# A change to a kernel

A Trainium2 kernel in Tile. Each change is traced through the code before it is run; then its result is given, and at the end why.

## The inputs

From the reference program:

~~~python
kernel_name = 'mk_decoder_postln_d1_seqx_r4_1e8efe'
~~~

The reference program's inputs, by name, type and shape:

~~~text
x: float32 [16, 112, 1024]
ctx_4096: float32 [16, 375, 1024]
L0_attn_w_gate: float32 [2752, 1024]
L0_attn_w_up: float32 [2752, 1024]
L0_attn_w_down: float32 [1024, 2752]
L0_xattn_Wq: float32 [1024, 1024]
L0_xattn_Wk: float32 [1024, 256]
L0_xattn_Wv: float32 [1024, 256]
L0_xattn_Wo: float32 [1024, 1024]
L0_ffn_qweight: int32 [1024, 128]
L0_ffn_qscale: float32 [8, 1024]
L0_ffn_qzeros: int32 [8, 1024]
~~~

## The kernel

This version passes the check below. Parts that the changes do not touch are left out, as marked.

~~~python
from collections import deque
from contextlib import ExitStack, contextmanager
import concourse.bass as bass
import concourse.tile as tile
from concourse import mybir
from concourse.bass import ds, ts
from concourse.masks import make_identity
from concourse._compat import with_exitstack
F32 = mybir.dt.float32
BF16 = mybir.dt.bfloat16
I32 = mybir.dt.int32
U16 = mybir.dt.uint16
U8 = mybir.dt.uint8
I8 = mybir.dt.int8
AF = mybir.ActivationFunctionType
ALU = mybir.AluOpType
AX = mybir.AxisListType
PSUM = bass.MemoryType.PSUM
DRAM = bass.MemoryType.DRAM
P = 128
B, S, D = 16, 112, 1024
NT = B * S
TT = NT // P
KC = D // P
FF = 2752
TOPK = FF // 2
SK = 375
Q = 32
NKQ = -(-SK // Q)
SKP = NKQ * Q
NKP = -(-SK // P)
NH, NKV, HD = 32, 8, 32
REP = NH // NKV
KVD = NKV * HD
GB = 2
GT = GB * S
NG = 8
EPS = 1e-5
SCALE = HD ** (-0.5)
GATE_CHUNKS = [(0, 464), (464, 464), (928, 456), (1384, 456), (1840, 456), (2296, 456)]
FH = FF // 2
H_CHUNKS = [(h * FH + o, w) for h in range(2) for o, w in ((0, 512), (512, 512), (1024, 352))]
UPASS = 4
UW = FH // UPASS
KH = KC // 2
HK = -(-FH // P)
FULL, REST = FH // P, FH % P
NV = 928
NA = FF - NV
SOFT = 5
LAG = 5
EARLY = 1
UNPACK = 4
PIECES = 4
def layer_norm(nc, pool, y, out, negh):
    norm_apply(nc, y, out, *norm_stats(nc, pool, y, negh))
def norm_stats(nc, pool, y, negh):
    st = pool.tile([P, 2, 6], F32, tag="ln_st", name="ln_st")
    for i in range(2):
        nc.vector.bn_stats(st[:, i, :], y[:, ts(i, D // 2)])
    return norm_of(nc, pool, st, negh)
def norm_of(nc, pool, st, negh):
    mv = pool.tile([P, 2], F32, tag="ln_mv", name="ln_mv")
    rstd = pool.tile([P, 1], F32, tag="ln_rstd", name="ln_rstd")
    nc.vector.bn_aggr(mv, st.rearrange("p a b -> p (a b)"))
    nc.vector.tensor_scalar(rstd, mv[:, 1:2], EPS, None, ALU.add)
    nc.gpsimd.tensor_tensor(rstd, rstd, negh, ALU.pow)
    return mv[:, 0:1], rstd
def norm_apply(nc, y, out, mean, rstd):
    nc.vector.tensor_scalar(out, y, mean, rstd, ALU.subtract, ALU.mult)
@contextmanager
def as_written(nc, tc):
    block = nc.cur_bb.bb
    first = len(block.instructions)
    yield
    last = {}
    for ins in block.instructions[first:]:
        if ins.engine in last:
            tc.add_manual_dep(
# ... lines 80 to 84 left out
def gates_up_keys(
    nc, tc, ident, xT, wg, wu, ctxT, wk, wv, s_d, m_d, u_d, xs_d, hT_d, k_d, v_d, down, left,
    ps_g, ps_t
):
    search_ctx, io_ctx, w_ctx = (ExitStack() for _ in range(3))
    lo = left.enter_context(tc.tile_pool(name="g_lo", bufs=1, side="left"))
    work = search_ctx.enter_context(tc.tile_pool(name="g_work", bufs=1, side="left"))
    rows = search_ctx.enter_context(tc.tile_pool(name="g_rows", bufs=3, side="left"))
    small = search_ctx.enter_context(tc.tile_pool(name="g_small", bufs=3, side="left"))
    io = io_ctx.enter_context(tc.tile_pool(name="g_io", bufs=2, side="right"))
    wpool = w_ctx.enter_context(tc.tile_pool(name="g_w", bufs=1, side="right"))
    one = work.tile([P, 1], I32, tag="one", name="one")
    nc.vector.memset(one, 1)
    unit = work.tile([P, 1], BF16, tag="unit", name="unit")
    nc.vector.memset(unit, 1.0)
    wg_sb = wpool.tile([P, KC, FF], F32, tag="wg", name="wg_sb")
    def room(pool, tag, name, size, *shape, bufs=1):
        a = pool.tile([P, size], F32, tag=tag, name=name, bufs=bufs)
        n = 1
        for d in shape:
            n *= d
        a = a[:, :n]
        if len(shape) == 2:
            return a.rearrange("p (a b) -> p a b", b=shape[1])
        if len(shape) == 3:
            return a.rearrange("p (a b c) -> p a b c", b=shape[1], c=shape[2])
        return a
    xts, acts = {}, {}
    def load_x(t):
        xts[t] = room(io, "e", f"xT_{t}", 4 * KH * P, KC, P, bufs=2)
        nc.sync.dma_start(xts[t], xT[t])
    def sums_of_x(j):
        a, b = xts.pop(2 * j), xts[2 * j + 1]
        s = []
        for x, y, op in (
            (b[:, :KH], b[:, KH:], ALU.add), (0, a[:, :KH], ALU.subtract),
            (a[:, :KH], b[:, :KH], ALU.subtract), (a[:, KH:], 1, ALU.subtract),
        ):
            i = len(s)
            s.append(room(io, "s", f"xs_{j}_{i}", 512, KH, P, bufs=5))
            x, y = (s[z] if isinstance(z, int) else z for z in (x, y))
            nc.gpsimd.tensor_tensor(s[i], x, y, op)
            nc.gpsimd.dma_start(xs_d[j][:, i], s[i])
    def gate_chunk(t, c):
        off, w = GATE_CHUNKS[c]
        if c == t % 2 and t + 1 < TT:
            load_x(t + 1)
        if c == 2 and t + 1 == TT:
            load_first(0)
        if c == 2 and t == 2:
            load_weights(0)
        if c == 2 and t == 6:
            sum_weights(0)
        pg = ps_g.tile([P, 512], F32, tag="pg", name=f"pg_{t}_{c}")
        for kc in range(KC):
            nc.tensor.matmul(
                pg[:, :w], xts[t][:, kc, :], wg_sb[:, kc, ds(off, w)],
                start=(kc == 0), stop=(kc == KC - 1),
            )
        if c == 0 and t % 2:
            sums_of_x(t // 2)
        def evacuate():
            s = io.tile([P, 512], F32, tag="s", name=f"s_{t}_{c}", bufs=5)
            nc.scalar.activation(s[:, :w], pg[:, :w], AF.Sigmoid)
            nc.vector.tensor_mul(s[:, :w], s[:, :w], pg[:, :w])
            nc.gpsimd.dma_start(s_d[t][:, ds(off, w)], s[:, :w])
        return evacuate
    stores = deque()
    def store_later(to, a):
        stores.append((to, a))
    def issue(keep):
        while len(stores) > keep:
            nc.sync.dma_start(*stores.popleft())
    pairs = TT // 2
    n_up = UPASS * pairs
    w_up, first, rest, live = {}, {}, {}, {}
    def load_weights(p):
        if p % 2:
            u = room(upool[0], "w0", f"u0_{p}", 3 * KH * UW, 3, KH, UW)
            v = room(upool[0], "w1", f"u1_{p}", 4 * KH * UW, 4, KH, UW)
        else:
            u = room(lo, "lo0", f"u0_{p}", 5120, 3, KH, UW)
            v = room(lo, "lo1", f"u1_{p}", 5632, 4, KH, UW)
        for to, k, h in ((u[:, 0], 0, 0), (u[:, 2], 0, 1), (v[:, 0], 1, 0), (v[:, 1], 1, 1)):
            nc.sync.dma_start(to, wu[:, ts(k, KH), ds(h * FH + p * UW, UW)])
        w_up[p] = u, v
    def sum_weights(p):
        u, v = w_up[p]
        b11, t1, b12, b21, b22, t2, t4 = (
            z.rearrange("p k n -> p (k n)")
            for z in (u[:, 0], u[:, 1], u[:, 2], v[:, 0], v[:, 1], v[:, 2], v[:, 3])
        )
        for to, x, y in ((t1, b12, b11), (t2, b22, t1), (b12, b22, b12), (t4, b21, t2)):
            nc.gpsimd.tensor_tensor(to, x, y, ALU.subtract)
    def load_first(i):
        j = i % pairs
        a = first[i] = room(io, "e", f"xe_{i}", 4 * KH * P, 4, KH * P, bufs=2)
        nc.sync.dma_start(a[:, :2], xT[2 * j].rearrange("p (h k) n -> p h (k n)", h=2))
        nc.sync.dma_start(a[:, 2:], xs_d[j].rearrange("p h k n -> p h (k n)")[:, :2])
    def load_rest(i):
        j = i % pairs
        a = rest[i] = room(upool[0], "l", f"xl_{i}", 3 * KH * P, 3, KH * P, bufs=2)
        nc.sync.dma_start(a[:, :2], xs_d[j].rearrange("p h k n -> p h (k n)")[:, 2:])
        nc.sync.dma_start(a[:, 2], xT[2 * j + 1][:, KH:].rearrange("p k n -> p (k n)"))
    def side_loads(i):
        if i + 1 < n_up:
            load_first(i + 1)
            load_rest(i + 1)
        p, at = divmod(i, pairs)
        if at == 1 and 0 < p < UPASS - 1:
            load_weights(p + 1)
        if at == (4 if p else 2) and p < UPASS - 1:
            sum_weights(p + 1)
        if i == n_up - 4:
            load_keys()
    s_order = [(i, t, h) for i in range(n_up) for t, h in ((0, 0), (0, 1), (1, 0), (1, 1))]
    s_ahead = deque()
    def load_s():
        if s_order:
            i, t, h = s_order.pop(0)
            p, j = divmod(i, pairs)
            s = room(io, "s", f"us_{i}_{t}_{h}", 512, UW, bufs=5)
            nc.sync.dma_start(s, s_d[2 * j + t][:, ds(h * FH + p * UW, UW)])
            s_ahead.append((i, t, h, s))
    def up_unit(i, what):
        p, j = divmod(i, pairs)
# ... lines 211 to 223 left out
        m = ps_g.tile([P, 512], F32, tag="pg", name=f"pu_{i}_{b}")[:, :UW]
# ... lines 225 to 228 left out
        def own(tag):
            st[tag] = room(upool[0], tag, f"{tag}_{i}", 384, UW, bufs=3 if tag == "u" else 2)
            return st[tag]
        def store(t, h, tag):
            a = st.pop(tag)
            *of, s = s_ahead.popleft()
            assert of == [i, t, h]
            nc.gpsimd.tensor_tensor(a, a, s, ALU.mult)
            store_later(u_d[2 * j + t][:, ds(h * FH + p * UW, UW)], a)
            load_s()
        def evacuate():
            if what == "A11 B11":
                nc.scalar.copy(own("c11"), m)
            elif what == "S2 T2":
                nc.vector.tensor_add(own("u"), st["c11"], m)
            elif what == "A12 B21":
                nc.vector.tensor_add(st["c11"], st["c11"], m)
                store(0, 0, "c11")
            elif what == "S1 T1":
                nc.scalar.copy(own("m5"), m)
            elif what == "S4 B22":
                nc.vector.tensor_add(own("c12"), st["u"], m)
                nc.gpsimd.tensor_tensor(st["c12"], st["c12"], st["m5"], ALU.add)
                store(0, 1, "c12")
            elif what == "S3 T3":
                nc.vector.tensor_add(st["u"], st["u"], m)
            else:
                nc.vector.tensor_add(own("c21"), st["u"], m)
                store(1, 0, "c21")
                nc.gpsimd.tensor_tensor(st["u"], st["u"], st.pop("m5"), ALU.add)
                store(1, 1, "u")
        return evacuate
    ctxs, kv = {}, {}
    def load_ctx(b):
        tag, size = ("w0", 3 * KH * UW) if b % 2 else ("ctx", KC * SK)
        ctxs[b] = room(upool[0], tag, f"ctx_{b}", size, KC, SK)
        nc.sync.dma_start(ctxs[b], ctxT[b])
    def load_keys():
        kv["k"] = upool[0].tile([P, KC, KVD], F32, tag="wk", name="wk_sb")
        nc.sync.dma_start(kv["k"], wk)
        load_ctx(0)
    def kv_unit(b, u):
        if b == u == 0:
            kv["v"] = room(upool[0], "w1", "wv_sb", 4 * KH * UW, KC, KVD)
            nc.sync.dma_start(kv["v"], wv)
            for tag, n in (("lo0", 10), ("lo1", 11)):
                to_load.extend(down.place(lo, tag, n, 1))
        next_turn()
        if u == (1 if b else 0) and b + 1 < B:
            load_ctx(b + 1)
        load_down()
        c = ctxs[b]
        pk = ps_g.tile([P, 512], F32, tag="pg", name=f"pk_{b}_{u}")
        if u < 2:
            n, w, to = P, SK, k_d[b, :, u, :]
            for kc in range(KC):
                nc.tensor.matmul(
                    pk[:, :SK], kv["k"][:, kc, ts(u, P)], c[:, kc, :],
                    start=(kc == 0), stop=(kc == KC - 1),
                )
        else:
            at = (u - 2) * P
            n, w, to = min(P, SK - at), KVD, v_d[b, ds(at, P), :]
            for kc in range(KC):
                nc.tensor.matmul(
                    pk[:n, :KVD], c[:, kc, ds(at, n)], kv["v"][:, kc, :],
                    start=(kc == 0), stop=(kc == KC - 1),
                )
        def evacuate():
            o = room(upool[0], "u", f"kv_{b}_{u}", 384, SK, bufs=3)
            if n < P:
                nc.gpsimd.memset(o[P - Q :, :w], 0.0)
            nc.scalar.copy(o[:n, :w], pk[:n, :w])
            store_later(to, o[:, :w])
        return evacuate
    to_load = deque()
    def load_down():
        if to_load:
            to_load.popleft()()
    to_turn = deque((t, c) for t in range(TT) for c in range(len(H_CHUNKS)))
    found, asked, ready = set(), deque(), deque()
    n_asked = 0
    def load_turn():
        nonlocal n_asked
        if not to_turn or to_turn[0][0] not in found or len(asked) + len(ready) > 3:
            return
        t, c = to_turn.popleft()
        off, w = H_CHUNKS[c]
        s = io.tile([P, 512], F32, tag="s", name=f"hs_{t}_{c}", bufs=5)[:, :w]
        tag = ("c11", "c12")[n_asked % 2]
        m = room(upool[0], tag, f"hm_{t}_{c}", 384, 384, bufs=2).bitcast(BF16)[:, :w]
        n_asked += 1
        nc.sync.dma_start(s, u_d[t][:, ds(off, w)])
        nc.sync.dma_start(m, m_d[t][:, ds(off, w)])
        asked.append((t, c, s, m))
    def next_turn():
        if ready:
            turn(*ready.popleft())
        if asked:
            t, c, s, m = asked.popleft()
            nc.gpsimd.tensor_tensor(s, s, m, ALU.mult)
            ready.append((t, c, s))
        load_turn()
        if len(asked) < 2:
            load_turn()
    def turn(t, c, h):
        off, w = H_CHUNKS[c]
        k0, nk = off // FH * HK + off % FH // P, -(-w // P)
        pt = ps_t.tile([P, 512], F32, tag="pt", name=f"pt_{t}_{c}").rearrange(
            "p (k n) -> p k n", k=4
        )
        if c % 2:
            hT = room(upool[0], "l", f"hT_{t}_{c}", 3 * KH * P, 4, P, bufs=2)
        else:
            hT = room(io, "e", f"hT_{t}_{c}", 4 * KH * P, 4, P, bufs=2)
        for k in range(nk):
# ... lines 345 to 354 left out
    def load_row(t):
        acts[t] = rows.tile([P, FF], F32, tag="a", name=f"a_{t}")
        nc.sync.dma_start(acts[t], s_d[t])
    def start(t):
        nc.scalar.activation(acts[t], acts[t], AF.Abs)
        st = {k: small.tile([P, 1], F32, tag=k, name=f"{k}_{t}") for k in ("nlt", "sgn")}
        for k in ("cand", "next", "rej"):
            st[k] = small.tile([P, 1], I32, tag=k, name=f"{k}_{t}")
        nc.vector.memset(st["cand"].bitcast(F32), 2.0)
        state[t] = st
    def count(t, bit):
        st, a = state[t], acts[t]
        cand = st["cand"].bitcast(F32)
        jv = work.tile([P, NV], U8, tag="jv", name=f"jv_{t}")
        ja = work.tile([P, NA], I8, tag="ja", name=f"ja_{t}")
        nc.scalar.activation(
            ja, a[:, NV:], AF.Sign, bias=cand, scale=-1.0, accum_out=st["sgn"]
        )
        nc.vector.tensor_scalar(
            jv, a[:, :NV], cand, -(TOPK - 1 - NA / 2), ALU.is_lt, ALU.add, accum_out=st["nlt"]
        )
        nc.vector.tensor_scalar(st["next"], st["cand"], (1 << bit) >> 1, None, ALU.bitwise_xor)
    def update(t, bit):
        st = state[t]
        nc.vector.tensor_scalar(st["rej"], st["nlt"], -2.0, st["sgn"], ALU.mult, ALU.is_lt)
        nc.vector.tensor_scalar(
            st["cand"], st["rej"], bit, st["next"], ALU.logical_shift_left, ALU.bitwise_xor
        )
    def finish(t):
        st, a = state.pop(t), acts.pop(t)
        e = work.tile([P, FF], BF16, tag="e", name=f"e_{t}")
        c = work.tile([P, FF], U16, tag="c", name=f"c_{t}")
        m = work.tile([P, FF], BF16, tag="m", name=f"m_{t}")
        late = c.bitcast(BF16)
        for k in ("p", "over", "left"):
            st[k] = small.tile([P, 1], F32, tag=k, name=f"{k}_{t}")
        cand = st["cand"].bitcast(F32)
        n = FF // PIECES
        def value():
            nc.vector.tensor_copy(st["p"], cand)
            nc.vector.tensor_tensor(st["cand"], st["p"].bitcast(I32), one, ALU.add)
            nc.vector.tensor_scalar(m, a, cand, None, ALU.is_lt, ALU.add, accum_out=st["nlt"])
            nc.vector.tensor_scalar(
                st["sgn"], st["nlt"], float(TOPK - 1), cand, ALU.is_le, ALU.mult
            )
            nc.vector.tensor_scalar(st["over"], st["nlt"], float(TOPK - 1), None, ALU.is_gt)
            nc.vector.tensor_scalar(st["left"], st["nlt"], -1.0, float(TOPK), ALU.mult, ALU.add)
            nc.vector.tensor_max(st["p"], st["p"], st["sgn"])
        def equal():
            nc.vector.tensor_scalar(e, a, st["p"], None, ALU.is_equal)
        def above():
            nc.vector.tensor_scalar(m, a, st["p"], None, ALU.is_gt)
        def rank(i):
            at = ts(i, n)
            nc.vector.tensor_tensor_scan(
                c[:, at], unit.to_broadcast([P, n]), e[:, at],
                c[:, i * n - 1 : i * n] if i else 0.0, ALU.mult, ALU.add,
            )
        def behind_left():
            nc.vector.tensor_scalar(
                st["left"], c[:, FF - 1 :], st["over"], st["left"], ALU.mult, ALU.add
            )
            nc.vector.tensor_scalar(late, c, st["left"], None, ALU.is_gt)
        def mask(i):
            at = ts(i, n)
            nc.gpsimd.tensor_tensor(e[:, at], e[:, at], late[:, at], ALU.mult)
            nc.gpsimd.tensor_tensor(m[:, at], m[:, at], e[:, at], ALU.add)
            if i == PIECES - 1:
                nc.gpsimd.dma_start(m_d[t], m)
                found.add(t)
        pieces.extend([value, equal, above])
        pieces.extend(lambda i=i: rank(i) for i in range(PIECES))
        pieces.append(behind_left)
        pieces.extend(lambda i=i: mask(i) for i in range(PIECES))
    upool = []
    def swap():
        w_ctx.close()
        upool.append(w_ctx.enter_context(tc.tile_pool(name="u_w", bufs=1, side="right")))
        load_rest(0)
        load_weights(1)
    stream = deque()
    for t in range(TT):
        for c in range(len(GATE_CHUNKS)):
            stream.append((GATE_CHUNKS[c][1], lambda t=t, c=c: gate_chunk(t, c)))
    stream.append((0, swap))
    for i in range(n_up):
        for what in ("A11 B11", "S2 T2", "A12 B21", "S1 T1", "S4 B22", "S3 T3", "A22 T4"):
            stream.append((UW / 2, lambda i=i, what=what: up_unit(i, what)))
    for b in range(B):
        for u in range(2 + NKP):
            stream.append(((SK if u < 2 else KVD) + 29, lambda b=b, u=u: kv_unit(b, u)))
    pieces = deque()
    behind = deque()
    def settle(keep):
        while len(behind) > keep:
            behind.popleft()()
    def emit():
        w, what = stream.popleft()
        evacuate = what()
        if evacuate:
            behind.append(evacuate)
            settle(1)
            issue(2)
        return w
    load_x(0)
    for off, w in GATE_CHUNKS:
        for k in ([ts(i, 2) for i in range(KC // 2)] if off == 0 else [slice(0, KC)]):
            nc.sync.dma_start(wg_sb[:, k, ds(off, w)], wg[:, k, ds(off, w)])
    for _ in range(2 * len(GATE_CHUNKS) + 1):
        emit()
    half = 16
    ends = 2 * (2 + NKP)
    share = sum(w for w, _ in list(stream)[:-ends]) / (2 * half * TT)
    load_row(0)
    due = 0.0
    def beside():
        nonlocal due
        due += share
        if pieces:
            pieces.popleft()()
        while due > 0 and len(stream) > ends:
            due -= emit()
    for j in range(TT + 1):
        new, old = (j if j < TT else None), (j - 1 if j else None)
        if new is not None:
            start(new)
        for i in range(half):
            bit_n, bit_o = 30 - i, 30 - half - i
            if new is not None:
                count(new, bit_n)
            if old is not None and i:
                update(old, bit_o + 1)
            if new is not None:
                beside()
            if old is not None and bit_o >= 0:
                count(old, bit_o)
            if new is not None:
                update(new, bit_n)
            if old is not None:
                beside()
            if i == 3 * half // 4 and j + 1 < TT:
                load_row(j + 1)
        if old is not None:
            finish(old)
    while pieces:
        pieces.popleft()()
        if len(pieces) % 2 and stream:
            emit()
    search_ctx.close()
    to_load.extend(down.settle(left))
    while stream:
        emit()
    settle(0)
    while to_load:
        load_down()
    down.first_blocks()
    while to_turn or asked or ready:
        next_turn()
        issue(2)
    issue(0)
    w_ctx.close()
    io_ctx.close()
class Down:
    def __init__(self, nc, tc, negh, wd, hT_d, x, x1_d, ps):
        self.nc, self.tc, self.negh, self.wd, self.hT_d = nc, tc, negh, wd, hT_d
        self.x, self.x1_d, self.ps = x, x1_d, ps
        self.pairs = TT // 2
        self.parts = {"11": [], "21": []}
        self.asked = [(b, k) for b in ("11", "21") for k in range(HK)]
        self.n_blocks = 0
        self.live = {}
    def place(self, pool, tag, n, bufs):
        tile = pool.tile([P, n, 512], F32, tag=tag, name=f"wd_{len(self.asked)}", bufs=bufs)
        steps = []
        for i in range(n):
            b, k = self.asked.pop(0)
            if i and self.parts[b]:
                k0, a = self.parts[b][-1]
                self.parts[b][-1] = (k0, tile[:, i - (k - k0) : i + 1, :])
            else:
                self.parts[b].append((k, tile[:, i : i + 1, :]))
            at = (0 if b == "11" else FH) + k * P
            r = P if k < FULL else REST
            steps.append(
                lambda to=tile[:r, i, :], at=at, r=r: self.nc.sync.dma_start(
                    to, self.wd[ds(at, r), :512]
                )
            )
        return steps
    def chunk(self, b, k):
        k0, tile = [p for p in self.parts[b] if p[0] <= k][-1]
        return tile[:, k - k0, :]
    def settle(self, left):
        self.left = left
        self.a1 = left.enter_context(self.tc.tile_pool(name="d_a", bufs=1, side="left"))
        return self.place(self.a1, "wd", len(self.asked), 1)
    def block(self, t, h):
        pool = (self.a1, self.a2)[self.n_blocks // 4 % 2] if self.a2 else self.a1
        self.n_blocks += 1
        a = pool.tile([P, HK, P], F32, tag="h", name=f"h_{self.n_blocks}", bufs=4)
        h_d = self.hT_d[t]
        self.nc.sync.dma_start(a[:, :FULL, :], h_d[:, ds(h * HK, FULL), :])
        self.nc.sync.dma_start(a[:REST, FULL, :], h_d[:REST, h * HK + FULL, :])
        return a
    def first_blocks(self):
        self.a2 = None
        n = self.pairs
        self.order = [(j, h) for s in range(n + 1) for j, h in ((s, 0), (s - 1, 1)) if 0 <= j < n]
        self.ahead = deque(self.block(2 * j, h) for j, h in self.order[:3])
    def product(self, bank, a, b):
        for k in range(HK):
            r = P if k < FULL else REST
            self.nc.tensor.matmul(
                bank, a[:r, k, :], b(k)[:r],
                start=(k == 0), stop=(k == HK - 1),
            )
    def combine(self, engine, out, a, b, op):
        engine.tensor_tensor(out[:, :FULL], a[:, :FULL], b[:, :FULL], op)
        engine.tensor_tensor(out[:REST, FULL], a[:REST, FULL], b[:REST, FULL], op)
# ... lines 574 to 586 left out
    def bank(self, name):
        return self.ps.tile([P, 512], F32, tag="pg", name=name)
    def first_passes(self):
        nc, tc = self.nc, self.tc
        acc = self.left.enter_context(tc.tile_pool(name="d_acc", bufs=1, side="left"))
        with ExitStack() as ctx:
            self.a2 = ctx.enter_context(tc.tile_pool(name="d_a2", bufs=1, side="left"))
            w = ctx.enter_context(tc.tile_pool(name="d_w", bufs=1, side="right"))
            n = self.pairs
            b12, b22, t2 = (w.tile([P, HK, 512], F32, tag=k, name=k) for k in ("b12", "b22", "t2"))
            self.c11, self.u, self.v = (
                [acc.tile([P, 512], F32, tag=f"{k}{j}", name=f"{k}_{j}") for j in range(n)]
                for k in ("c11", "u", "v")
            )
            def load_chunk(to, i, k):
                r = P if k < FULL else REST
                nc.sync.dma_start(to[:r, k, :], self.wd[ds(i * FH + k * P, r), 512:])
            others = deque((to, i, k) for k in range(HK) for i, to in enumerate((b12, b22)))
            for s, (j, h) in enumerate(self.order):
                if s + 3 < len(self.order):
                    jj, hh = self.order[s + 3]
                    self.ahead.append(self.block(2 * jj, hh))
                for _ in range(min(3, len(others))):
                    load_chunk(*others.popleft())
                if s == 9:
                    self.combine(nc.vector, b12, b22, b12, ALU.subtract)
                    self.combine_parts(
                        "11", lambda k, t: t2[:, k : k + t.shape[1]],
                        lambda k, t: b12[:, k : k + t.shape[1]], lambda k, t: t, ALU.add,
                    )
                if s == len(self.order) - 3:
                    self.load_sums(0)
                a = self.ahead.popleft()
                p = self.bank(f"m{1 + h}_{j}")
                self.product(p, a, lambda k: self.chunk(("11", "21")[h], k))
                if h == 0:
                    nc.scalar.copy(self.u[j], p)
                else:
                    nc.vector.tensor_add(self.c11[j], self.u[j], p)
            self.combine_parts(
                "11", lambda k, t: t, lambda k, t: b22[:, k : k + t.shape[1]],
                lambda k, t: t2[:, k : k + t.shape[1]], ALU.subtract,
            )
            self.combine_parts(
                "21", lambda k, t: t, lambda k, t: t2[:, k : k + t.shape[1]],
                lambda k, t: t, ALU.subtract,
            )
            for j in range(n):
                if j + 1 < n:
                    self.load_sums(j + 1)
                else:
                    self.a2 = None
                    self.load_rest(0)
                s2, s3, s4 = self.live.pop(j)
                p, q, r = (self.bank(f"m{i}_{j}") for i in (6, 3, 7))
                self.product(p, s2, lambda k: t2[:, k, :])
                nc.vector.tensor_add(self.u[j], self.u[j], p)
                self.product(q, s4, lambda k: b22[:, k, :])
                nc.vector.tensor_add(self.v[j], self.u[j], q)
                self.product(r, s3, lambda k: b12[:, k, :])
                nc.vector.tensor_add(self.u[j], self.u[j], r)
    def load_sums(self, j):
        v = self.nc.vector
        a11, a12, a21, a22 = (self.block(2 * j + i, h) for i in range(2) for h in range(2))
        self.combine(v, a22, a21, a22, ALU.add)
        self.combine(v, a21, a11, a21, ALU.subtract)
        self.combine(v, a22, a22, a11, ALU.subtract)
        self.combine(v, a12, a12, a22, ALU.subtract)
        self.live[j] = a22, a21, a12
    def load_rest(self, j):
        a21, a22 = (self.block(2 * j + 1, h) for h in range(2))
        self.combine(self.nc.vector, a21, a21, a22, ALU.add)
        self.live[j] = a21, a22
    def last_pass(self, amid, beside):
        nc = self.nc
        with ExitStack() as ctx:
            ld = ctx.enter_context(self.tc.tile_pool(name="d_ld", bufs=4, side="right"))
            small = ctx.enter_context(self.tc.tile_pool(name="d_small", bufs=2, side="right"))
            def load_rows(j):
                ys = [ld.tile([P, D], F32, tag="y", name=f"y_{j}_{i}") for i in range(2)]
                for i, y in enumerate(ys):
                    nc.sync.dma_start(y, self.x[ts(2 * j + i, P), :])
                return ys
            def add_rows(j, ys):
                for i, h, c in ((0, 0, self.c11), (0, 1, self.v), (1, 1, self.u), (1, 0, self.u)):
                    y = ys[i][:, ts(h, 512)]
                    nc.gpsimd.tensor_tensor(y, y, c[j], ALU.add)
            def norm(j, i, y):
                layer_norm(nc, small, y, y, self.negh)
                nc.gpsimd.dma_start(self.x1_d[ts(2 * j + i, P), :], y)
            rows = {0: load_rows(0)}
            add_rows(0, rows[0])
            for j in range(self.pairs):
# ... lines 680 to 683 left out
                p, q = self.bank(f"m5_{j}"), self.bank(f"m4_{j}")
                self.product(p, s1, lambda k: self.chunk("11", k))
                nc.vector.tensor_add(y0[:, 512:], y0[:, 512:], p)
                nc.vector.tensor_add(y1[:, 512:], y1[:, 512:], p)
# ... lines 688 to 690 left out
                if j + 1 < self.pairs:
                    rows[j + 1] = load_rows(j + 1)
                self.product(q, a22, lambda k: self.chunk("21", k))
                nc.vector.tensor_tensor(y1[:, :512], y1[:, :512], q, ALU.subtract)
                norm(j, 1, y1)
# ... lines 696 to 699 left out
def unpack_steps(nc, pool, w_sb, qw, qs, qz):
    w, n = D // 8, P // NG
    loaded = {}
    def by_place(a):
        return a.unsqueeze(1).to_broadcast([P, UNPACK, w])
    def load(i):
        q = pool.tile([P, w], I32, tag="q", name=f"q_{i}")
        zi = pool.tile([P, w], I32, tag="zi", name=f"zi_{i}")
        sc = pool.tile([P, w], F32, tag="sc", name=f"sc_{i}")
        nc.scalar.dma_start(q, qw[:, ts(i, w)])
        for g in range(NG):
            nc.scalar.dma_start(zi[ts(g, n), :], qz[g : g + 1, ts(i, w)].to_broadcast([n, w]))
            nc.scalar.dma_start(sc[ts(g, n), :], qs[g : g + 1, ts(i, w)].to_broadcast([n, w]))
        loaded[i] = q, zi, sc
    def compute(i):
        q, zi, sc = loaded.pop(i)
        zf = pool.tile([P, w], F32, tag="zf", name=f"zf_{i}", bufs=1)
        nc.vector.tensor_copy(zf, zi)
        for j0 in range(0, 8, UNPACK):
            b = pool.tile([P, UNPACK, w], I32, tag="b", name=f"b_{i}_{j0}", bufs=1)
# ... lines 720 to 727 left out
            )
    return [[lambda i=i, step=step: step(i) for i in range(8)] for step in (load, compute)]
class Queries:
    def __init__(self, nc, tc, ctx, ident, x1_d, wq_sb, bank):
        self.nc, self.ident, self.x1_d, self.wq_sb, self.bank = nc, ident, x1_d, wq_sb, bank
        self.pool = ctx.enter_context(tc.tile_pool(name="q_work", bufs=1, side="right"))
        self.x1T, self.qT, self.xr = {}, {}, {}
    def fetch(self, queue, g, bb):
        self.xr[g, bb] = self.pool.tile([S, D], F32, tag="xr", name=f"xr_{g}_{bb}")
        queue.dma_start(self.xr[g, bb], self.x1_d[ds((g * GB + bb) * S, S), :])
    def rows(self, g, bb):
        nc = self.nc
        if bb == 0:
            self.x1T[g] = self.pool.tile([P, KC, GT], F32, tag="x1T", name=f"x1T_{g}")
            self.qT[g] = self.pool.tile([P, KC, GT], F32, tag="qT", name=f"qT_{g}", bufs=2)
        xr = self.xr.pop((g, bb))
        for k0 in range(0, KC, 4):
            pt = self.bank()[:, : 4 * S].rearrange("p (k s) -> p k s", k=4)
            for k in range(4):
                nc.tensor.transpose(pt[:, k, :], xr[:, ts(k0 + k, P)], self.ident[:S, :S])
            nc.scalar.copy(self.x1T[g][:, k0 : k0 + 4, ts(bb, S)], pt)
    def chunk(self, g, mc):
        nc = self.nc
        pq = self.bank()
        for kc in range(KC):
            nc.tensor.matmul(
                pq[:, :GT], self.wq_sb[:, kc, ts(mc, P)], self.x1T[g][:, kc, :],
                start=(kc == 0), stop=(kc == KC - 1),
            )
        nc.scalar.activation(self.qT[g][:, mc, :], pq[:, :GT], AF.Copy, scale=SCALE)
def attention_and_ffn(nc, tc, ident, ident_b, negh, x1_d, k_d, v_d, queries, wf_sb, wo, out):
    with ExitStack() as ctx:
        const = ctx.enter_context(tc.tile_pool(name="a_const", bufs=1))
        wo_sb = const.tile([P, KC, D], F32, tag="wo", name="wo_sb")
        ld = ctx.enter_context(tc.tile_pool(name="a_ld", bufs=2))
        work = ctx.enter_context(tc.tile_pool(name="a_work", bufs=2))
        small = ctx.enter_context(tc.tile_pool(name="a_small", bufs=3))
        ps = ctx.enter_context(tc.tile_pool(name="ps", bufs=3, space=PSUM))
        ps_s = ctx.enter_context(tc.tile_pool(name="ps_s", bufs=1, space=PSUM))
        ps_o = ctx.enter_context(tc.tile_pool(name="ps_o", bufs=1, space=PSUM))
        def bank():
            return ps.tile([P, 512], F32, tag="pg", name="bank")
        queries.bank = bank
        probs = work.tile([P, 3, 4, SKP], F32, tag="pr", name="probs", bufs=1)
        nc.vector.memset(probs[:, :, :, SK:], 0.0)
        keys, vals, aTs, squares, weights, sums_o = {}, {}, {}, {}, {}, {}
        def load_keys(b, c):
            keys[b, c] = ld.tile([P, SK], F32, tag="kT", name=f"kT_{b}_{c}")
            nc.sync.dma_start(keys[b, c], k_d[b, :, c, :])
        def load_values(b, c):
            vals[b, c] = ld.tile([P, NKP, P], F32, tag="v", name=f"v_{b}_{c}")
            nc.sync.dma_start(
                vals[b, c], v_d[b].rearrange("(k p) n -> p k n", p=P)[:, :, ts(c, P)]
            )
        def scores(n):
# ... lines 783 to 786 left out
            sums = small.tile([P, 4], F32, tag="sums", name=f"sums_{n}", bufs=4)
            sc, nmax = [], []
            for h in range(2):
                sc.append(ps_s.tile([P, 2, 512], F32, tag=f"sc{h}", name=f"sc_{n}_{h}"))
                nmax.append(small.tile([P, 2], F32, tag=f"nmax{h}", name=f"nmax_{n}_{h}", bufs=2))
# ... lines 792 to 805 left out
        def normalize(n, sums):
            pr = probs[:, n % 3, :, :SK]
            nc.vector.reciprocal(sums, sums)
            nc.gpsimd.tensor_tensor(
                pr, pr, sums.unsqueeze(2).to_broadcast([P, 4, SK]), ALU.mult
            )
        def square(n):
            if n % 2 == 0:
                squares[n // 2] = work.tile(
# ... lines 815 to 824 left out
            wt = weights[n // 2] = work.tile(
                [P, NKP, 4, 2, P], F32, tag="wt", name=f"weights_{n // 2}"
            )
            by_part = sq.rearrange("p (k j) u f -> p k j u f", j=4)
            for i in range(16):
                j, m = divmod(i, 4)
                queue = nc.gpsimd if i >= 16 - SOFT else nc.sync
                queue.dma_start(wt[ts(m, Q), :, j], by_part[ts(j, Q), :, m])
        def values(n):
# ... lines 834 to 836 left out
            if r == 1:
                sums_o[b, c] = ps_o.tile([P, REP, P], F32, tag="po", name=f"po_{b}_{c}")
            o = sums_o[b, c]
            for k in range(NKP):
                for i in range(4):
                    nc.tensor.matmul(
                        o[ts(i, HD), r - 1 : r + 1].rearrange("p u (j f) -> p j u f", f=Q),
                        vt[:, k, ts(i, HD)], wt[:, k, :, :, ts(i, Q)],
                        start=(k == 0), stop=(k == NKP - 1),
                    )
            if r == 1:
# ... lines 848 to 850 left out
            while at < (b + 1) * S:
                t = at // P
                w = min((t + 1) * P, (b + 1) * S) - at
                if t not in aTs:
                    aTs[t] = work.tile([P, 2, REP, P], F32, tag="aT", name=f"aT_{t}", bufs=3)
# ... lines 856 to 859 left out
        class Tail:
            live = 0
            def __init__(self, t):
                self.t = t
                Tail.live += 1
                self.xt = ld.tile([P, D], F32, tag="x1", name=f"x1_{t}", bufs=3)
                nc.scalar.dma_start(self.xt, x1_d[ts(t, P), :])
            def project(self, i):
                aT = aTs[self.t]
                pp = bank()
                for h in range(2):
                    for r in range(REP):
                        nc.tensor.matmul(
                            pp[:, :256], aT[:, h, r, :], wo_sb[:, h * REP + r, ts(i, 256)],
                            start=(h == 0 and r == 0), stop=(h == 1 and r == REP - 1),
                        )
                x = self.xt[:, ts(i, 256)]
# ... lines 877 to 879 left out
            def project_halves(self, h, pp):
                aT = aTs[self.t]
                for i in range(2):
                    for r in range(REP):
                        nc.tensor.matmul(
                            pp[:, i, :], aT[:, h, r, :], wo_sb[:, h * REP + r, ts(i, 512)],
                            start=(h == 0 and r == 0), stop=(h == 1 and r == REP - 1),
                        )
                    if h == 1:
                        x = self.xt[:, ts(i, 512)]
                        nc.vector.tensor_add(x, x, pp[:, i, :])
            def stats(self):
                mean, self.rstd = norm_stats(nc, small, self.xt, negh)
                self.shift = small.tile([P, 1], F32, tag="shift", name=f"shift_{self.t}")
                nc.gpsimd.tensor_scalar(
                    self.shift, mean, self.rstd, -1.0, ALU.mult, ALU.mult
                )
            def apply(self):
                nc.scalar.activation(
                    self.xt, self.xt, AF.Identity, bias=self.shift, scale=self.rstd
                )
            def normed(self):
                self.apply()
                self.xb = work.tile([P, D], BF16, tag="xb", name=f"xb_{self.t}", bufs=1)
                nc.vector.tensor_copy(self.xb, self.xt)
            def turn(self):
                self.x2T = work.tile([P, 8, P], BF16, tag="x2T", name=f"x2T_{self.t}", bufs=1)
                pt = bank().bitcast(BF16).rearrange("p (j t) -> p j t", j=8)
                by_place = self.xb.rearrange("t (p j) -> t j p", j=8)
                for j in range(8):
                    nc.tensor.transpose(pt[:, j, :], by_place[:, j, :], ident_b)
                nc.scalar.copy(self.x2T, pt)
            def packed(self):
                for i in range(2):
                    pf = bank()
                    for j in range(8):
                        nc.tensor.matmul(
                            pf, self.x2T[:, j, :], wf_sb[:, j, ts(i, 512)],
                            start=(j == 0), stop=(j == 7),
                        )
                    yb = self.xb[:, ts(i, 512)]
                    nc.scalar.copy(yb, pf)
                    x = self.xt[:, ts(i, 512)]
                    nc.gpsimd.tensor_tensor(x, x, yb, ALU.add)
            def last(self):
                n = D // 2
                self.stats()
                self.xb = work.tile([P, D], BF16, tag="xb", name="xb_last", bufs=1)
# ... lines 928 to 933 left out
                self.x2T = work.tile([P, 8, P], BF16, tag="x2T", name="x2T_last", bufs=1)
                by_place = self.xb.rearrange("t (p j) -> t j p", j=8)
                for h in range(2):
# ... lines 937 to 939 left out
                    if h:
                        nc.vector.tensor_copy(self.x2T[:, 4:], pt)
                    else:
                        nc.scalar.copy(self.x2T[:, :4], pt)
                nc.scalar.activation(
# ... lines 945 to 949 left out
                st = small.tile([P, 2, 6], F32, tag="ln_st", name="ln_st_last")
# ... lines 951 to 962 left out
                self.shift = small.tile([P, 1], F32, tag="shift", name="shift_last")
# ... lines 964 to 972 left out
                )
                nc.sync.dma_start(out[ts(self.t, P), n:], self.xt[:, n:])
            def store(self):
                self.apply()
                nc.scalar.dma_start(out[ts(self.t, P), :], self.xt)
                Tail.live -= 1
        units = [(b, c, r) for b in range(B) for c in range(2) for r in range(REP)]
        n_units = len(units)
        per_group = n_units // (B // GB)
        load_keys(0, 0)
# ... lines 983 to 986 left out
        for i in range(4):
            for r in range(REP):
                nc.sync.dma_start(by_rep[ts(i, HD), r], by_head[ts(r, HD), i])
        asked, behind, light = deque((0, mc) for mc in range(EARLY, KC)), deque(), {}
        turned, fetched, when = GB, GB, 0
        sums, tails = {}, {}
        done = soon = 0
        def at(n, step):
            light.setdefault(n, []).append(step)
        def piece(n):
            i = next((i for i, (first, *_) in enumerate(behind) if first <= n), None)
            if i is None:
                return False
            _, tail, part = behind[i]
            del behind[i]
            if part < 4:
                tail.project(part)
                if part == 3:
                    at(n + 1, tail.stats)
                    at(n + 2, tail.normed)
                    at(n + 3, tail.turn)
                    behind.appendleft((n + 4, tail, 4))
            else:
                tail.packed()
                at(n + 1, tail.stats)
                at(n + 2, tail.store)
            return True
        def lights(n):
            for step in light.pop(n, []):
                step()
        def attend(m):
            nonlocal soon, done
            b, c, r = units[m]
            while r == 3 and ((b + 1) * S - 1) // P - 3 in aTs:
                piece(n)
            values(m)
            if r == 3 and m // 4 + 2 < 2 * B:
                load_values(b + 1, c)
            if r == 3 and c == 0:
                soon = (b + 1) * S // P
            while (c, r) == (1, 3) and (done + 1) * P <= (b + 1) * S:
                if done not in tails:
                    tails[done] = Tail(done)
                tail = tails.pop(done)
                behind.extend((n + 1, tail, i) for i in range(4))
                done += 1
        for n in range(n_units):
            b, c, r = units[n]
            if n % 4 == 1 and n // 4 + 1 < 2 * B:
                load_keys(*divmod(n // 4 + 1, 2))
            sums[n] = scores(n)
            if n:
                normalize(n - 1, sums.pop(n - 1))
            if n > 1:
                square(n - 2)
            due = asked and n >= asked[0][0] * per_group + asked[0][1] - 2
            if due or (not piece(n) and asked):
                queries.chunk(*asked.popleft())
            if n == 0:
                queries.chunk(*asked.popleft())
            if n > LAG and (n - LAG) % 2:
                attend(n - LAG)
            due = (turned // GB - 1) * per_group if turned % GB == 0 else when + 2
            if not asked and turned < B and n >= due:
                when = n
                queries.rows(turned // GB, turned % GB)
                turned += 1
                if turned % GB == 0:
                    asked.extend((turned // GB - 1, mc) for mc in range(KC))
            if fetched == turned < B:
                queries.fetch(nc.scalar, fetched // GB, fetched % GB)
                fetched += 1
            lights(n)
            if done + len(tails) < soon and Tail.live < 3:
                tails[done + len(tails)] = Tail(done + len(tails))
        n = n_units
        normalize(n - 1, sums.pop(n - 1))
        square(n - 2)
        square(n - 1)
        tail = Tail(TT - 1)
        pp = ps_s.tile([P, 2, 512], F32, tag="sc0", name="pp_last")
        def step(n):
            while piece(n):
                pass
            lights(n)
# ... lines 1072 to 1080 left out
        tail.project_halves(1, pp)
        while behind or light:
            piece(n)
            lights(n)
# ... lines 1085 to 1104 left out
):
    nc = tc.nc
    const = ctx.enter_context(tc.tile_pool(name="const", bufs=1))
    dram = ctx.enter_context(tc.tile_pool(name="dram", bufs=1, space=DRAM))
    ident = const.tile([P, P], F32, tag="ident", name="ident")
    make_identity(nc, ident)
    ident_b = const.tile([P, P], BF16, tag="ident_b", name="ident_b")
    nc.vector.tensor_copy(ident_b, ident)
    negh = const.tile([P, 1], F32, tag="negh", name="negh")
    nc.gpsimd.memset(negh, -0.5)
    s_d = [dram.tile([P, FF], F32, tag=f"s{t}", name=f"s_d{t}") for t in range(TT)]
    m_d = [dram.tile([P, FF], BF16, tag=f"m{t}", name=f"m_d{t}") for t in range(TT)]
    u_d = [dram.tile([P, FF], F32, tag=f"u{t}", name=f"u_d{t}") for t in range(TT)]
    xs_d = [
        dram.tile([P, 4, KH, P], F32, tag=f"xs{j}", name=f"xs_d{j}") for j in range(TT // 2)
    ]
    k_d = dram.tile([B, P, 2, SK], F32, tag="k", name="k_d")
    v_d = dram.tile([B, SKP, KVD], F32, tag="v", name="v_d")
    x1_d = dram.tile([NT, D], F32, tag="x1", name="x1_d")
    hT_d = [dram.tile([P, 2 * HK, P], F32, tag=f"h{t}", name=f"hT_d{t}") for t in range(TT)]
    with as_written(nc, tc):
        with ExitStack() as psum:
            ps_g = psum.enter_context(tc.tile_pool(name="ps_g", bufs=6, space=PSUM))
            ps_t = psum.enter_context(tc.tile_pool(name="ps_t", bufs=2, space=PSUM))
            with ExitStack() as left:
                down = Down(nc, tc, negh, wd, hT_d, x, x1_d, ps_g)
                gates_up_keys(
                    nc, tc, ident, xT, wg, wu, ctxT, wk, wv, s_d, m_d, u_d, xs_d, hT_d, k_d, v_d,
                    down, left, ps_g, ps_t,
                )
                down.first_passes()
                a_w = ctx.enter_context(tc.tile_pool(name="a_w", bufs=1, side="right"))
                wq_sb = a_w.tile([P, KC, D], F32, tag="wq", name="wq_sb")
                wf_sb = a_w.tile([P, 8, D], BF16, tag="wf", name="wf_sb")
                queries = Queries(nc, tc, ctx, ident, x1_d, wq_sb, lambda: down.bank("pq"))
                with tc.tile_pool(name="q", bufs=2, side="right") as q_pool:
                    def load_wq(i):
                        nc.scalar.dma_start(wq_sb[:, :, ts(i, D // 4)], wq[:, :, ts(i, D // 4)])
                    loads, computes = unpack_steps(nc, q_pool, wf_sb, qw, qs, qz)
                    amid, beside = ([[] for _ in range(TT // 2)] for _ in range(2))
                    for i, j in enumerate((1, 1, 2, 3, 4, 4, 5, 6)):
                        amid[j].append(computes[i])
                    for i, j in enumerate((0, 0, 1, 1, 2, 3, 4, 4)):
                        beside[j].append(loads[i])
                    for i in range(4):
                        beside[i // 2].append(lambda i=i: load_wq(i))
                    beside[4].append(lambda: queries.fetch(nc.sync, 0, 0))
                    beside[5] += [lambda: queries.rows(0, 0), lambda: queries.fetch(nc.sync, 0, 1)]
                    beside[6].append(lambda: queries.rows(0, 1))
                    down.last_pass(amid, beside)
            for mc in range(EARLY):
                queries.chunk(0, mc)
        attention_and_ffn(nc, tc, ident, ident_b, negh, x1_d, k_d, v_d, queries, wf_sb, wo, out)
def _lay_out(i):
    import numpy as np
    def rows(w):
        return w.reshape(KC, P, -1).transpose(1, 0, 2)
# ... lines 1162 to 1164 left out
    return {
        "x": x,
        "xT": x.reshape(TT, P, KC, P).transpose(0, 3, 2, 1),
        "ctxT": i["ctx_4096"].reshape(B, SK, KC, P).transpose(0, 3, 2, 1),
        "wg": rows(i["L0_attn_w_gate"].T),
# ... lines 1170 to 1179 left out
def kernel(**inputs):
# ... lines 1181 to 1187 left out
    for name, a in _lay_out(inputs).items():
        a = _np.ascontiguousarray(a)
        arrays[f"in_{name}_dram"] = a
        args.append(nc.dram_tensor(f"in_{name}_dram", a.shape, _mybir.dt.from_np(a.dtype), kind="ExternalInput").ap())
    args.append(nc.dram_tensor("out_0_dram", (NT, D), F32, kind="ExternalOutput").ap())
# ... lines 1193 to 1197 left out
~~~

## The check

Each version is built for the chip and then run in the instruction-level simulator with its race detector on. The run must end, and the outputs must be finite and agree with the reference within bounds. A version can fail by a data race, a semaphore race, a deadlock, NaN or inf, wrong values, a read of memory that it has not written, or a refusal by the build. The simulator fills memory that was never written with NaN and refuses most reads of bytes that still belong to an earlier tile. Tile gives a tile its slot at its first write; tiles of one tag take their slots in the order in which the code first writes them, while other ready work may be reordered; a deadlock over slots is found when the kernel is built.

## Change 1, to the kernel above

~~~diff
--- before.py
+++ after.py
@@ -151,10 +151,10 @@
         return evacuate
     stores = deque()
     def store_later(to, a):
-        stores.append((to, a))
-    def issue(keep):
-        while len(stores) > keep:
-            nc.sync.dma_start(*stores.popleft())
+        stores.append((len(stream), to, a))
+    def issue(behind=2):
+        while stores and stores[0][0] >= len(stream) + behind:
+            nc.sync.dma_start(*stores.popleft()[1:])
     pairs = TT // 2
     n_up = UPASS * pairs
     w_up, first, rest, live = {}, {}, {}, {}
@@ -274,9 +274,12 @@
             for tag, n in (("lo0", 10), ("lo1", 11)):
                 to_load.extend(down.place(lo, tag, n, 1))
         next_turn()
+        if u == 0 and b < B // 2:
+            next_turn()
         if u == (1 if b else 0) and b + 1 < B:
             load_ctx(b + 1)
-        load_down()
+        if u in (1, 3):
+            load_down()
         c = ctxs[b]
         pk = ps_g.tile([P, 512], F32, tag="pg", name=f"pk_{b}_{u}")
         if u < 2:
@@ -425,6 +428,8 @@
         pieces.extend([value, equal, above])
         pieces.extend(lambda i=i: rank(i) for i in range(PIECES))
         pieces.append(behind_left)
+        if t + 1 < TT:
+            pieces.extend([lambda: None] * 6)
         pieces.extend(lambda i=i: mask(i) for i in range(PIECES))
     upool = []
     def swap():
@@ -454,7 +459,7 @@
         if evacuate:
             behind.append(evacuate)
             settle(1)
-            issue(2)
+            issue()
         return w
     load_x(0)
     for off, w in GATE_CHUNKS:
@@ -507,10 +512,12 @@
     settle(0)
     while to_load:
         load_down()
+    while to_turn:
+        next_turn()
+        issue(0)
     down.first_blocks()
-    while to_turn or asked or ready:
+    while asked or ready:
         next_turn()
-        issue(2)
     issue(0)
     w_ctx.close()
     io_ctx.close()
~~~

### Trace

1. The diff, hunk by hunk.
 - `store_later` stamps each pending store with `len(stream)`, and `issue(behind=2)` releases by stamp instead of by count.
 - `kv_unit` calls `next_turn()` a second time when `u == 0 and b < 8`, touching tags `s`, `c11`, `c12`, `e`, `l` and `ps_t`. `load_down()` runs only for u = 1, 3, touching `lo0` and `lo1`.
 - `finish` puts six empty pieces before the masks for t < 13.
 - `emit` calls `issue()`.
 - At the tail, turns are driven until `to_turn` is empty with `issue(0)`. Then `down.first_blocks()` runs, then the remaining turns, then `issue(0)`.

2. Names. The parameter `behind` hides the deque only inside `issue`, where it serves only as a number. `stream` is assigned later in the same enclosing function, before any call. The tuple `(len, to, a)` is unpacked with `popleft()[1:]`, leaving `(to, a)` for `dma_start`. Stamps never rise along the deque because `stream` only shrinks, so testing the head suffices. The names resolve.

3. When does a store leave? Unit n's `evacuate` runs in emit n+1 through `settle(1)`. Its stamp is L(n+1), and `stores[0][0] >= len(stream) + 2` holds at the end of emit n+3.
 - kv tiles: `room(upool[0], "u", ..., bufs=3)`. Unit n+3 first writes its `o` in emit n+4, after store n was written in n+3. Three slots suffice.
 - Up units: let A11 of i=27 be emit k. The A12 store is stamped in k+3 and leaves in k+5. The S4 store is stamped in k+5 and leaves in k+7. The two A22 stores are stamped in k+7 and leave in k+9. Within the up phase, a two-slot tag returns 14 emits later.
 - Crossover on `u`: kv(0,0), kv(0,1) and kv(0,2) write in k+8, k+9 and k+10 over u_25, u_26 and u_27. The last was stored in k+9, before its reuse.

4. Does the doubled `next_turn()` in kv(0,0), emit k+7, load over a tile whose reader or store is not yet written?
 - The first call finds `ready` and `asked` empty and loads chunks 0 and 1. The second call multiplies chunk 0 and loads chunk 2, since 1+1 is not above 3.
 - `hm` tags: chunk 0 takes c11_26's slot, chunk 1 takes c12_26's, chunk 2 takes c11_27's. c11_27's store left in k+5.
 - Chunk 3 comes in kv(0,1), emit k+8, over c12_27. That store left at the end of k+7. This is tight, but the store is earlier on the sync queue.
 - `s` has 5 slots, and the last five `us` tiles are i=26 (1,1) and the four of i=27. Chunks 0, 1 and 2 follow the multiplications written in k, k+3 and k+5. Chunk 3 follows the i=27 (1,0) multiplication, written in k+7 by `settle(1)` before kv(0,1) starts.
 - Every reuse follows the last use in code order, so there is no circular wait here.

5. `hT` tiles: `e` and `l` with two slots each, alternating with c, so turn T+4 reuses turn T's slot. Most of `turn` after the allocation is left out, including its store. Taking it to go through `store_later`, a turn in emit n leaves at the end of n+2.
 - Doubles are five emits apart, so any three consecutive emits hold at most four turns. A double in n gives A, B; then C in n+1, D in n+2, and E in n+3, after A left.
 - A middle check through the context load at emit E=(b,1): `load_ctx(b + 1)` waits for kv(b-1,4), emit E-2. The transposes there need a `ps_t` slot, hence the copy two turns earlier, hence a store six turns earlier. That turn ran no later than E-7, so its store left by E-5, ahead of the load.

6. Outstanding inputs. `len(asked) + len(ready) > 3` stops at four, within five `s` slots and two each of `c11` and `c12`. A tile in `ready` no longer needs its `m`. The doubled call cannot exceed this limit, as both `load_turn` calls pass it.

7. The empty pieces. A t < 13 now has 3+4+1+6+4 = 18 pieces. For t ≤ 11, 32 calls of `beside` follow before the next `finish`, which is enough. For t=12 only the 16 calls of j=14 follow, so two masks remain when `finish(13)` appends. Does t=13 overwrite `e`, `c` or `m`, each with one buffer?
 The deque runs mask(2) and mask(3) of t=12, including `nc.gpsimd.dma_start(m_d[t], m)`, before `value` of t=13 first writes `m`. `work.tile` in `finish` writes nothing by itself, so the slot order holds. `found.add(t)` still follows the DMA, so no turn reads `m_d` early. The small tags have three slots, and `value` of t is popped in the first `beside` after its `finish`, before the slot returns.

8. `load_down()`. There are 2·11 = 22 chunks: 21 are queued in kv(0,0), and one comes from `settle`. Calls at u=1 and u=3 number up to 32. Any rest is drained by `while to_load`, which precedes `first_blocks` and every product. `lo0` and `lo1` held the p=2 weights, last used by i=20. Every chunk still gets its write.

9. The tail. After the search, 2+12 = 14 pieces remain, and emits occur at 13, 11, 9, 7, 5, 3 and 1 left: seven emits. The stream held ten, so three remain, all after `found` has 13. They ask for at most 2+1+1 of t=13's six chunks, so `to_turn` is not empty and the first new loop runs.
 - All t are in `found`, and each trip drains `ready`, so the loop ends. `issue(0)` with an empty stream releases every stamp ≥ 0.
 - At the last emit, stamp 2 leaves and at most two turns stay pending. The first trip adds a third turn before its `issue(0)`, within four slots.
 - The final kv `evacuate` in `settle(0)` reuses the slot of the unit three back, whose stamp of 2 has left.

10. `down.first_blocks()` asks for (0,0), (1,0), (0,1): `hT_d[0]` and `hT_d[2]`. Were those stores written earlier? Their chunks are the earliest of 84, and `issue(0)` has just emptied `stores`. The loads use fresh `h` slots (3 of 4), so they wait on no pending turn.
 The last loop issues nothing but runs at most four turns on four `hT` slots whose former owners are stored. Then `issue(0)` writes the rest before `first_passes` asks for another block.

11. Engine order. Each added gpsimd multiplication waits only for sync loads written before it. Those loads wait on uses written earlier still (steps 4 to 6), so code order is a valid execution order. The DMA page of the Trainium skill says two DMAs on one queue are not ordered in completion. Here store-then-load pairs on DRAM and slots are tracked as tile dependencies, not left to queue position.

12. Weighing. No fault was met. The riskiest access is chunk 3's `m` load over c12_27 in kv(0,1); it is closed by `while stores and stores[0][0] >= len(stream) + behind`, which releases that store at the end of kv(0,0). The unseen end of `turn` leaves some doubt. The forecast is that the version passes.

Verdict before the run: it passes the check (chance of passing: 89 in 100).

### Result

The version passed the check. It also gave the right result on a Trainium2 chip.

## Why change 1 passed

A near version deadlocked:

~~~text
DeadlockException: Deadlock detected!
Tile kv_13_3_8813 (needed by I-8814, InstTensorCopy from kernel.py::304) is waiting for a slot of tag 'u' of pool 'u_w' (bufs=3); all of that tag's slots are held by kv_13_0_8740, kv_13_1_8766, kv_13_2_8792.
Tile m_13_8822 (needed by I-8846, InstTensorScalarPtr from kernel.py::399) is waiting for a slot of tag 'm' of pool 'g_work' (bufs=1); all of that tag's slots are held by m_12_8525.
If the tiles on a line above must be live at the same time, raise bufs= for their tag or give some of them another tag.
  line 1200, in kernel: with _tile.TileContext(nc) as tc:
~~~

From that version to this one:

~~~diff
--- before.py
+++ after.py
@@ -152,8 +152,8 @@
     stores = deque()
     def store_later(to, a):
-        stores.append((to, a))
-    def issue(keep):
-        while len(stores) > keep:
-            nc.sync.dma_start(*stores.popleft())
+        stores.append((len(stream), to, a))
+    def issue(behind=2):
+        while stores and stores[0][0] >= len(stream) + behind:
+            nc.sync.dma_start(*stores.popleft()[1:])
     pairs = TT // 2
     n_up = UPASS * pairs
@@ -460,5 +460,5 @@
             behind.append(evacuate)
             settle(1)
-            issue(5 if len(stream) < B * (2 + NKP) else 2)
+            issue()
         return w
     load_x(0)
@@ -515,5 +515,5 @@
     while to_turn:
         next_turn()
-        issue(2)
+        issue(0)
     down.first_blocks()
     while asked or ready:
~~~

It holds because a pending store is released by age in emits rather than by queue length. Tag `u` has three slots. Unit n evacuates in emit n+1 with stamp `len(stream)`, and `stores[0][0] >= len(stream) + behind` writes its store at the end of emit n+3. Unit n+3 first writes its tile in emit n+4, whether or not turns also add stores.

The near version shows what that prevents. B * (2 + NKP) is 80, so it used `issue(5 ...)` during the key units. When kv_13_3's copy was emitted, the stores of kv_13_0, kv_13_1 and kv_13_2 were at most three of five allowed entries, unless turn stores pushed them out. Turns had likely run dry: t ≤ 11 gives 72 chunks, `next_turn` had been called 78 times, and the six empty pieces delay `found`. All three `u` slots were then held by tiles whose stores came later in the code, which is what the message reports.

The m_13 line is likely a consequence: kv_13_4's `nc.gpsimd.memset` waits for the same tag ahead of t=12's last mask on gpsimd. The deciding rule comes from the code and the message: where each engine keeps the written order, a slot's releasing store must not stand behind work that waits for the tile that reuses the slot; here, writing the store before that tile secures this.

The trace in hindsight. The forecast was right. Step 3 decided it: store n leaves in n+3 and the reuse comes in n+4, which is exactly the gap the near version lost. The trace did not note that count-based release with a count of five, as in the near version, depends on turns supplying stores, but its closure does not need that.

Step 7 has a false remark: "`value` of t is popped in the first `beside` after its `finish`". For t=13 no `beside` follows. Two masks of t=12 go first, and `value` is the third piece popped in `while pieces`. The order still holds.

Step 5 and the turn counts in steps 9 and 10 rested on the left-out end of `turn`, assumed to use `store_later`; the pass is consistent with that.

To carry over. When a change alters how long stores are held back, count for each tag whether the store is written before the tile that reuses its slot, including stretches where the other producers feeding the queue run dry.
